# A change to a kernel

A Trainium2 kernel in raw Bass. Each change is traced through the code before it is run; then its result is given, and at the end why.

## The kernel

This version passes the check below. Parts that the changes do not touch are left out, as marked.

~~~python
from contextlib import ExitStack
import numpy as np
import concourse.bass as bass
# ... lines 4 to 9 stand in the diff
P = 128
SEQ = 64
TILES = 16
HEADS, HD = 16, 64
PAIRS = HEADS // 2
DEPTH = 6
WINDOW = 32
# ... lines 17 to 22 left out
def build(nc, a, out):
    ctx = ExitStack()
    with ctx:
        def sb(name, shape, dt=F32):
            return ctx.enter_context(nc.sbuf_tensor(name, shape, dt))
# ... lines 28 to 30 left out
        primed = []
        def sem(name, first=0):
            s = ctx.enter_context(nc.semaphore(name))
            if first:
                primed.append((s, first))
            return s
        k.x = sb("x_all", [P, TILES, P])
        k.y = sb("y_all", [P, TILES, P])
        k.ident = sb("ident", [P, P])
        k.shift = sb("shift", [P, P])
        k.ones = sb("ones", [1, P])
        k.onescol = sb("onescol", [P, 1])
        k.power = sb("power", [P, HEADS])
# ... lines 44 to 50 left out
        k.qT = sb("qT", [P, 2, PAIRS, P])
        k.kT = sb("kT", [P, 2, PAIRS, P])
        k.v2 = sb("v2", [P, 2, 2, 512])
        k.logit = sb("logit", [P, 2, HEADS, SEQ])
        k.prob = sb("prob", [P, 2, HEADS, SEQ])
        k.probT = sb("probT", [P, PAIRS, P])
        k.oT = sb("oT", [P, PAIRS, P])
        k.top = sb("top", [P, 2, HEADS])
        k.den = sb("den", [P, 2, HEADS])
        k.rden = sb("rden", [P, 2, HEADS])
        k.w0 = pb("w0", [P, 1024])
        k.w1 = pb("w1", [P, 1024])
        k.w2 = pb("w2", [P, 1024])
        k.pt = pb("pt", [P, 512])
        k.py = pb("py", [P, 512])
# ... lines 66 to 69 left out
        k.a_ty = k.a_ty.rearrange("p (h n) -> p h n", h=PAIRS)
        k.a_lo = sb("a_lo", [P, PAIRS])
        k.a_to0 = sb("a_to0", [P, PAIRS])
        k.a_to1 = sb("a_to1", [1, P])
        k.a_mask = sb("a_mask", [P, SEQ])
        k.b_wqkv = sb("b_wqkv", [P, 3072])
        k.b_wo = sb("b_wo", [P, PAIRS, P])
        k.b_scales = sb("b_scales", [P, 4 * HD])
        k.rope = sb("rope", [P, 4 * HD])
        k.rot = sb("rot", [P, 4, HD])
        k.band = sb("band", [P, SEQ])
        k.ytile = sb("ytile", [P, 2, P])
# ... lines 82 to 90 stand in the diff
        k.c_b2 = sb("c_b2", [1, P])
        k.xs = sb("xs", [P, 2, 4, P])
        k.xnT = sb("xnT", [P, 2, 512])
        k.gate = sb("gate", [P, 3, 512])
        k.hid = sb("hid", [P, 3, 512])
        k.stats4 = sb("stats4", [P, TILES, 6])
# ... lines 97 to 103 left out
        k.s_v = sb("s_v", [P, 2, 2, PAIRS, 2, 8])
        k.s_rows = sb("s_rows", [P, P])
        k.s_oT = sb("s_oT", [P, P])
        k.wmax = sb("wmax", [P, 4])
        k.wmaxT = sb("wmaxT", [4, 1])
        k.wdiag = sb("wdiag", [4, 4])
# ... lines 110 to 115 stand in the diff
        k.f_ws = sb("f_ws", [P, 1])
        k.f_bias = sb("f_bias", [P, P])
        k.f_scale = sb("f_scale", [P, TILES])
        k.f_rscale = sb("f_rscale", [P, TILES])
        k.m_proj = sb("m_proj", [P, 9, 4, P])
        k.m_bfc = sb("m_bfc", [P, 9, 4])
# ... lines 122 to 129 left out
        k.m_tri = sb("m_tri", [P, SEQ])
# ... lines 131 to 137 left out
        k.s_k8 = wide(k.straight).rearrange("p (s j n) -> p s j n", s=2, j=8)
        k.m_scaled = wide(k.xs).rearrange("p (s j n) -> p s j n", s=2, j=4)
        k.f_int, k.f_mag = (wide(k.sq)[:, i * P:(i + 1) * P].bitcast(mybir.dt.int32) for i in range(2))
        k.f_val, k.f_low = (wide(k.sq)[:, i * P:(i + 1) * P] for i in range(2, 4))
        k.f_q, k.f_qT = (k.prob[:, i, :, :].rearrange("p h n -> p (h n)").bitcast(BF16)
                         .rearrange("p (t n) -> p t n", n=P) for i in range(2))
        k.m_xT = k.qT[:, :, :, :].rearrange("p a h n -> p (a h n)").rearrange("p (q n) -> p q n", q=4)
        k.m_projT = k.kT[:, :, :, :].rearrange("p a h n -> p (a h n)")
        k.m_sq = k.logit[:, :, :, :].rearrange("p a h n -> p (a h n)")
        k.m_greater = k.sq[:, 0, :, :].rearrange("p h n -> p (h n)").rearrange("p (t m) -> p t m", t=TILES)
        k.m_equal = k.sq[:, 1, :, :].rearrange("p h n -> p (h n)").rearrange("p (t m) -> p t m", t=TILES)
        k.m_gateT = k.v2[0:9, :, :, :].rearrange("p a b n -> p (a b n)")
        k.m_hid = [b[:, :, :, :].rearrange("p a h n -> p (a h n)").rearrange("p (c n) -> p c n", c=4)
                   for b in (k.straight, k.turned)]
        k.loaded = sem("loaded")
# ... lines 153 to 159 stand in the diff
        k.k_psum = sem("k_psum", PHANTOM)
        k.v_psum = sem("v_psum", PHANTOM)
        k.qT_ready = sem("qT_ready", PHANTOM)
        k.kT_ready = sem("kT_ready", PHANTOM)
        k.v_ready = sem("v_ready", PHANTOM)
        k.s_psum = sem("s_psum", PHANTOM)
        k.masked = sem("masked", PHANTOM)
        k.top_ready = sem("top_ready", PHANTOM)
        k.shifted = sem("shifted", PHANTOM)
# ... lines 169 to 171 left out
        k.prob_ready = sem("prob_ready", PHANTOM)
        k.pT_psum = sem("pT_psum", PHANTOM)
        k.pT_ready = sem("pT_ready", PHANTOM)
        k.o_psum = sem("o_psum", PHANTOM)
        k.oT_ready = sem("oT_ready", PHANTOM)
        k.y_psum = sem("y_psum", PHANTOM)
        k.updated = sem("updated", PHANTOM)
        k.ctx_loaded = [sem("ctx_even"), sem("ctx_odd")]
        k.norm = Names()
        k.norm.stat = sem("norm_stat", PHANTOM)
        k.norm.mv = sem("norm_mv", PHANTOM)
        k.norm.eps = sem("norm_eps", PHANTOM)
        k.norm.rstd = sem("norm_rstd", PHANTOM)
        k.norm.normed = sem("norm_normed", PHANTOM)
# ... lines 186 to 189 left out
        k.all_normed = sem("all_normed")
        B = PHANTOM + TILES
        k.b_loaded = sem("b_loaded")
        k.rot_ready = sem("rot_ready")
        k.y_copied = sem("y_copied", B)
        k.half_shifted = sem("half_shifted", B)
        k.q_squared = sem("q_squared", B)
        k.k_squared = sem("k_squared", B)
        k.q_turned = sem("q_turned", B)
# ... lines 199 to 208 stand in the diff
        k.k_final = sem("k_final", B)
        k.qT_psum = sem("qT_psum", B)
        k.kT_psum = sem("kT_psum", B)
        k.c_loaded = sem("c_loaded")
        k.sh_psum = sem("sh_psum", PHANTOM)
        k.xs_low = sem("xs_low", PHANTOM)
# ... lines 215 to 226 left out
        k.y_done = sem("y_done", PHANTOM)
        k.d = Names()
        k.d.xT_psum = sem("small_xT_psum", PHANTOM)
        k.d.xT_ready = sem("small_xT_ready", PHANTOM)
        k.d.q_psum = sem("small_q_psum", PHANTOM)
        k.d.k_psum = sem("small_k_psum", PHANTOM)
        k.d.v_psum = sem("small_v_psum", PHANTOM)
        k.d.q_ready = sem("small_q_ready", PHANTOM)
        k.d.k8_ready = sem("small_k8_ready", PHANTOM)
        k.d.v_ready = sem("small_v_ready", PHANTOM)
        k.d.s_psum = sem("small_s_psum", PHANTOM)
        k.d.top = sem("small_top", PHANTOM)
        k.d.shifted = sem("small_shifted", PHANTOM)
# ... lines 240 to 242 left out
        k.d.pT_psum = sem("small_pT_psum", PHANTOM)
        k.d.pT_ready = sem("small_pT_ready", PHANTOM)
        k.d.o_psum = sem("small_o_psum", PHANTOM)
        k.d.rows = sem("small_rows", PHANTOM)
        k.d.o_turned = sem("small_o_turned", PHANTOM)
        k.d.oT_ready = sem("small_oT_ready", PHANTOM)
        k.d.y_psum = sem("small_y_psum", PHANTOM)
        k.d.updated = sem("small_updated", PHANTOM)
        k.quant = Names()
        k.quant.wmax = sem("quant_wmax")
        k.quant.turned = sem("quant_turned")
        k.quant.diag = sem("quant_diag")
        k.quant.spread = sem("quant_spread")
        k.quant.done = sem("quant_done")
# ... lines 257 to 259 left out
        k.f.turned = sem("fp8_turned")
        k.f.qT = sem("fp8_qT")
        k.f.product = sem("fp8_product")
        k.f.done = sem("fp8_done")
        k.e = []
        for n in (2, 3):
# ... lines 266 to 268 left out
            e.turned = sem(f"experts{n}_turned")
# ... lines 270 to 276 left out
            e.done = sem(f"experts{n}_done")
# ... lines 278 to 287 left out
        e.norm2 = sem("experts3_norm2")
        e.floor = sem("experts3_floor")
        e.rnorm = sem("experts3_rnorm")
# ... lines 291 to 293 left out
        out_psum, scaled, added = (sem("experts_" + name, PHANTOM) for name in ("out_psum", "scaled", "added"))
# ... lines 295 to 300 left out
        def _(sp):
            sync_program(nc, sp, k, a, out)
        @block.tensor
        def _(pe):
            tensor_program(nc, pe, k)
        @block.scalar
        def _(act):
            scalar_program(nc, act, k)
        @block.vector
        def _(dve):
            vector_program(nc, dve, k)
        @block.gpsimd
        def _(pool):
# ... lines 314 to 316 left out
def steps(eng, first, step):
    with eng.Fori(1, TILES - 2, 2) as t:
        step(first + t, 1, t)
        step(first + t + 1, 0, t + 1)
    step(first + (TILES - 1), 1, TILES - 1)
def tile(ap, t):
    return ap[:, t, :] if isinstance(t, int) else ap[:, bass.ds(t, 1), :].rearrange("p a n -> p (a n)")
def cross0_tensor(pe, k, first):
    def front(T, s):
# ... lines 326 to 346 left out
    def step(T, s, t):
        front(T, s)
        attend_tail_tensor(pe, k, T - 1, 1 - s, k.a_ty, k.a_to1, k.qT_ready)
        wait_apart(pe, k, k.qT_ready, T + 1)
        pe.wait_ge(k.kT_ready, T + 1)
        scores_tensor(pe, k, s)
# ... lines 353 to 358 left out
def wait_apart(eng, k, s, value):
    if not isinstance(value, int):
        eng.to_reg(value)
    eng.wait_ge(k.consts, 5)
    eng.wait_ge(s, value)
# ... lines 364 to 367 left out
def scores_tensor(pe, k, s):
    for h in range(PAIRS):
        for p in range(2):
            for b in range(2):
                r = slice(64 * p, 64 * p + 64)
                c = slice(64 * b, 64 * b + 64)
                mm = pe.matmul(k.w1[c, 512 * p + 64 * h:512 * p + 64 * h + 64], k.qT[r, s, h, c],
                               k.kT[r, s, h, c], start=True, stop=True)
    mm.then_inc(k.s_psum, 1)
def attend_tail_tensor(pe, k, T, s, w_out, b_out, w0_free, ahead=1):
# ... lines 378 to 380 left out
        mm = pe.transpose(k.w2[:, h * P:(h + 1) * P], k.prob[:, s, 2 * h:2 * h + 2, :].rearrange("p a m -> p (a m)"), k.ident[:, :])
# ... lines 382 to 395 left out
        mm = pe.matmul(k.py[:, 0:P], k.oT[:, h, :], w_out[:, h, :],
                       start=(h == 0), stop=(b_out is None and h == PAIRS - 1))
    if b_out is not None:
        mm = pe.matmul(k.py[:, 0:P], k.ones[0:1, :], b_out[0:1, :], start=False, stop=True)
    mm.then_inc(k.y_psum, 1)
def cross0_scalar(act, k, first):
    def front(T, s):
        act.wait_ge(k.xT_psum, T + 1)
        act.copy(k.xT[:, s, :], k.pt[:, 0:P]).then_inc(k.xT_ready, 1)
    def fill(T, s):
        act.wait_ge(k.k_psum, T + 1)
        act.copy(k.kT[:, s, :, :], k.w1[:, :]).then_inc(k.kT_ready, 1)
        act.wait_ge(k.v_psum, T + 1)
        act.copy(k.v2[:, s, :, :], k.w2[:, :]).then_inc(k.v_ready, 1)
    def step(T, s, t):
        front(T, s)
        exp_scalar(act, k, T - 1, 1 - s, 0.125)
        fill(T, s)
        probT_scalar(act, k, T - 1)
# ... lines 415 to 419 left out
def exp_scalar(act, k, T, s, scale):
    act.wait_ge(k.shifted, T + 1)
    act.activation(k.prob[:, s, :, :], k.logit[:, s, :, :], ACT.Exp, scale=scale).then_inc(k.exp_ready, 1)
def probT_scalar(act, k, T):
    act.wait_ge(k.pT_psum, T + 1)
    act.wait_ge(k.o_psum, T)
    act.copy(k.probT[:, :, :], k.w2[:, :]).then_inc(k.pT_ready, 1)
def softmax_shift_vector(dve, k, T, s, mask):
    dve.wait_ge(k.s_psum, T + 1)
    flat = k.logit[:, s, :, :]
    dve.tensor_tensor(flat.rearrange("p (h a) m -> p a h m", a=2),
                      k.w1[:, :].rearrange("p (a h m) -> p a h m", a=2, m=SEQ),
                      mask[:, None, None, :].broadcast_to([P, 2, PAIRS, SEQ]), ALU.add).then_inc(k.masked, 1)
    dve.wait_ge(k.masked, T + 1)
    dve.tensor_reduce(k.top[:, s, :], flat, AX.X, ALU.max).then_inc(k.top_ready, 1)
    dve.wait_ge(k.top_ready, T + 1)
    dve.tensor_tensor(flat, flat, k.top[:, s, :, None].broadcast_to([P, HEADS, SEQ]),
                      ALU.subtract).then_inc(k.shifted, 1)
def softmax_sum_vector(dve, k, T, s):
    dve.wait_ge(k.exp_ready, T + 1)
    dve.tensor_reduce(k.den[:, s, :], k.prob[:, s, :, :], AX.X,
                      ALU.add).then_inc(k.den_ready, 1)
    dve.wait_ge(k.den_ready, T + 1)
    dve.reciprocal(k.rden[:, s, :], k.den[:, s, :]).then_inc(k.rden_ready, 1)
def softmax_scale_gpsimd(pool, k, T, s):
    pool.wait_ge(k.rden_ready, T + 1)
    flat = k.prob[:, s, :, :]
    pool.tensor_tensor(flat, flat, k.rden[:, s, :, None].broadcast_to([P, HEADS, SEQ]),
                       ALU.mult).then_inc(k.prob_ready, 1)
# ... lines 449 to 455 left out
def rstd_gpsimd(pool, k, n, T, s):
    pool.wait_ge(n.mv, T + 1)
    pool.tensor_tensor(k.rstd[:, s, :], k.mv[:, s, 1:2], k.eps[:, 0:1], ALU.add).then_inc(n.eps, 1)
    pool.wait_ge(n.eps, T + 1)
    pool.tensor_tensor(k.rstd[:, s, :], k.rstd[:, s, :], k.power[:, 0:1], ALU.pow).then_inc(n.rstd, 1)
def cross0_vector(dve, k, first):
    def norm(T, s, t):
        rows = tile(k.x, t)
        stats_vector(dve, k, k.norm, T, s, rows)
        dve.wait_ge(k.xT_psum, T - 1)
        normalise_vector(dve, k, k.norm, T, s, rows, k.normed[:, s, :]).then_inc(k.norm.normed, 1)
    def q_bias(T, s):
        dve.wait_ge(k.q_psum, T + 1)
        dve.tensor_tensor(k.qT[:, s, :, :], k.w0[:, :].rearrange("p (h n) -> p h n", n=P),
                          k.a_lo[:, :, None].broadcast_to([P, PAIRS, P]), ALU.add).then_inc(k.qT_ready, 1)
    def tail(T, t):
        dve.wait_ge(k.o_psum, T + 1)
        dve.wait_ge(k.y_psum, T)
        dve.tensor_tensor(k.oT[:, :, :], k.w0[:, :].rearrange("p (h n) -> p h n", n=P),
                          k.a_to0[:, :, None].broadcast_to([P, PAIRS, P]), ALU.add).then_inc(k.oT_ready, 1)
        dve.wait_ge(k.y_psum, T + 1)
        dve.tensor_tensor(tile(k.x, t), tile(k.x, t), k.py[:, 0:P], ALU.add).then_inc(k.updated, 1)
    def step(T, s, t):
        norm(T, s, t)
        softmax_shift_vector(dve, k, T - 1, 1 - s, k.a_mask)
        q_bias(T, s)
        softmax_sum_vector(dve, k, T - 1, 1 - s)
        tail(T - 1, t - 1)
# ... lines 484 to 486 left out
    last = first + TILES - 1
# ... lines 488 to 490 left out
def cross0_gpsimd(pool, k, first):
    def step(T, s, t):
        rstd_gpsimd(pool, k, k.norm, T, s)
        softmax_scale_gpsimd(pool, k, T - 1, 1 - s)
    rstd_gpsimd(pool, k, k.norm, first, 0)
    steps(pool, first, step)
    softmax_scale_gpsimd(pool, k, first + TILES - 1, 1)
def fresh_vector(dve, k, n):
    with dve.Fori(0, TILES) as t:
# ... lines 500 to 505 left out
    for t in range(TILES):
        last = dve.tensor_scalar(k.y[:, t, :], k.x[:, t, :], k.mv4[:, t, 0:1], k.rstd4[:, t:t + 1],
                                 ALU.subtract, ALU.mult)
    last.then_inc(k.all_normed, 1)
def fresh_gpsimd(pool, k, n):
    pool.wait_ge(k.all_mv, n)
    pool.tensor_tensor(k.rstd4[:, :], k.mv4[:, :, 1], k.eps[:, 0:1].broadcast_to([P, TILES]),
                       ALU.add).then_inc(k.all_eps, 1)
# ... lines 514 to 676 stand in the diff
        pe.wait_ge(k.xnT_ready, Q)
        pe.matmul(k.pt[:, 0:256].rearrange("p (j d) -> p j d", j=4), k.shift[:, :], k.y[:, 4 * q:4 * q + 4, 64:P],
                  start=True, stop=True).then_inc(k.sh_psum, 1)
        pe.wait_ge(k.quad_normed, Q + 1)
        pe.wait_ge(k.xs_high, Q + 1)
        for j in range(4):
            mm = pe.transpose(k.pt[:, j * P:(j + 1) * P], k.xs[:, s, j, :], k.ident[:, :])
        mm.then_inc(k.quad_turned, 1)
    def hidden(Q, s):
        pe.wait_ge(k.xnT_ready, Q + 1)
        for c, (at, n) in enumerate(CHUNKS):
            w = (k.w0, k.w1, k.w2)[c]
# ... lines 689 to 692 left out
    def output(Q):
        pe.wait_ge(k.y_done, Q)
# ... lines 695 to 702 left out
    pe.wait_ge(k.updated, first + TILES)
# ... lines 704 to 709 left out
def gated_scalar(act, k, first, qfirst):
    def front(Q, q, s):
        act.wait_ge(k.quad_turned, Q - 1)
        act.copy(k.xs[:, s, :, 0:64], k.y[:, 4 * q:4 * q + 4, 0:64]).then_inc(k.xs_low, 1)
        act.wait_ge(k.sh_psum, Q + 1)
        act.copy(k.xs[:, s, :, 64:P], k.pt[:, 0:256].rearrange("p (j d) -> p j d", j=4)).then_inc(k.xs_high, 1)
# ... lines 716 to 721 left out
    act.wait_ge(k.updated, first + TILES)
# ... lines 723 to 728 left out
def gated_vector(dve, k, first, qfirst):
    def front(Q, q, s):
        dve.wait_ge(k.xs_low, Q + 1)
        dve.wait_ge(k.xs_high, Q + 1)
        for j in range(4):
            last = dve.bn_stats(k.stats4[:, 4 * s + j, :], k.xs[:, s, j, :])
        last.then_inc(k.quad_stat, 1)
        wait_apart(dve, k, k.quad_stat, Q + 1)
        for j in range(4):
            last = dve.bn_aggr(k.mv4[:, 4 * s + j, :], k.stats4[:, 4 * s + j, :])
        last.then_inc(k.quad_mv, 1)
        dve.wait_ge(k.quad_rstd, Q + 1)
        for j in range(4):
            last = dve.tensor_scalar(k.xs[:, s, j, :], k.xs[:, s, j, :], k.mv4[:, 4 * s + j, 0:1],
                                     k.rstd4[:, 4 * s + j:4 * s + j + 1], ALU.subtract, ALU.mult)
        last.then_inc(k.quad_normed, 1)
        dve.wait_ge(k.quad_turned, Q + 1)
        dve.tensor_scalar(k.xnT[:, s, :], k.pt[:, :], k.c_cols[:, 0:1], k.c_cols[:, 1:2],
                          ALU.mult, ALU.add).then_inc(k.xnT_ready, 1)
    def hidden(Q):
        for c, (at, n) in enumerate(CHUNKS):
            dve.wait_ge(k.gated, 3 * Q + (c + 1))
            dve.wait_ge(k.out_psum, Q)
            dve.scalar_tensor_tensor(out=k.hid[0:n, c, :], in0=(k.w0, k.w1, k.w2)[c][0:n, 512:1024],
                                     scalar=k.c_cols[0:n, 2 + c:3 + c], in1=k.gate[0:n, c, :],
                                     op0=ALU.add, op1=ALU.mult).then_inc(k.hid_ready, 1)
    def output(Q, q):
        dve.wait_ge(k.out_psum, Q + 1)
        rows = k.y[:, 4 * q:4 * q + 4, :].rearrange("p j n -> p (j n)")
        dve.tensor_tensor(rows, rows, k.py[:, :], ALU.add).then_inc(k.y_done, 1)
# ... lines 759 to 765 left out
def gated_gpsimd(pool, k, first, qfirst):
    for q in range(QUADS):
# ... lines 768 to 770 left out
        pool.tensor_tensor(r, k.mv4[:, 4 * s:4 * s + 4, 1], k.eps[:, 0:4], ALU.add).then_inc(k.quad_eps, 1)
        pool.wait_ge(k.quad_eps, Q + 1)
        pool.tensor_tensor(r, r, k.power[:, 0:4], ALU.pow).then_inc(k.quad_rstd, 1)
def small_tensor(pe, k, n):
    d, first = k.d, PHANTOM + TILES * n
    def front(T, s):
        pe.wait_ge(k.norm.normed, T + (TILES + 1))
        pe.wait_ge(d.v_ready, T)
        pe.transpose(k.pt[:, 0:P], k.normed[:, s, :], k.ident[:, :]).then_inc(d.xT_psum, 1)
        pe.wait_ge(k.ctx_loaded[s], 8 * (T - s - first) + (16 + 128 * (n + 1)))
        pe.wait_ge(d.oT_ready, T - 1)
        pe.matmul(k.w0[:, 512:512 + P], k.s_w[:, n, 1, :], k.ctxT[:, s, :], start=True, stop=True).then_inc(d.k_psum, 1)
        pe.wait_ge(d.xT_ready, T + 1)
        pe.wait_ge(d.rows, T - 1)
        pe.matmul(k.w0[:, 0:P], k.s_w[:, n, 0, :], k.xT[:, s, :], start=True, stop=True).then_inc(d.q_psum, 1)
        for p in range(2):
            for b in range(2):
                mm = pe.matmul(k.pt[64 * p:64 * p + 64, 64 * b:64 * b + 64], k.ctxT[:, s, 64 * b:64 * b + 64],
                               k.s_w[:, n, 2, 64 * p:64 * p + 64], start=True, stop=True)
        mm.then_inc(d.v_psum, 1)
    def scores(T, s):
# ... lines 792 to 800 left out
    def tail(T, s, ahead=1):
# ... lines 802 to 821 left out
    def step(T, s, t):
        front(T, s)
        tail(T - 1, 1 - s)
        scores(T, s)
# ... lines 826 to 829 left out
def small_scalar(act, k, n, scale):
    d, first = k.d, PHANTOM + TILES * n
    def front(T, s):
        act.wait_ge(d.xT_psum, T + 1)
        act.copy(k.xT[:, s, :], k.pt[:, 0:P]).then_inc(d.xT_ready, 1)
        act.wait_ge(d.q_psum, T + 1)
        act.activation(k.s_qT[:, s, :], k.w0[:, 0:P], ACT.Identity, bias=k.s_cols[:, n, 0:1]).then_inc(d.q_ready, 1)
        act.wait_ge(d.v_psum, T + 1)
        for p in range(2):
            last = act.copy(k.s_v[64 * p:64 * p + 64, s, :, :, p, :],
                            k.pt[64 * p:64 * p + 64, 0:P].rearrange("p (b h d) -> p b h d", b=2, d=8))
        last.then_inc(d.v_ready, 1)
# ... lines 842 to 844 left out
    def tail(T):
        act.wait_ge(d.pT_psum, T + 1)
        act.wait_ge(d.o_psum, T)
        act.copy(k.probT[:, :, :], k.w2[:, :]).then_inc(d.pT_ready, 1)
        act.wait_ge(d.o_turned, T + 1)
        act.wait_ge(d.y_psum, T)
        act.activation(k.s_oT[:, :], k.w0[:, 512:512 + P], ACT.Identity,
                       bias=k.s_cols[:, n, 2:3]).then_inc(d.oT_ready, 1)
    def step(T, s, t):
        exp(T - 1, 1 - s)
        front(T, s)
        tail(T - 1)
    front(first, 0)
    steps(act, first, step)
    last = first + TILES - 1
    exp(last, 1)
    tail(last)
def small_vector(dve, k, n):
    d, first = k.d, PHANTOM + TILES * n
    def norm(T, s, t):
        rows = tile(k.x, t)
        stats_vector(dve, k, k.norm, T + TILES, s, rows)
        dve.wait_ge(d.xT_psum, T - 1)
        normalise_vector(dve, k, k.norm, T + TILES, s, rows, k.normed[:, s, :]).then_inc(k.norm.normed, 1)
# ... lines 869 to 885 left out
    def tail(T, s, t):
        dve.wait_ge(d.o_psum, T + 1)
        dve.wait_ge(d.rden, T + 1)
        dve.wait_ge(d.o_turned, T)
        dve.tensor_tensor(k.s_rows[:, :].rearrange("p (h d) -> p h d", d=8),
                          k.w0[:, 0:P].rearrange("p (h d) -> p h d", d=8),
                          k.rden[:, s, :, None].broadcast_to([P, HEADS, 8]), ALU.mult).then_inc(d.rows, 1)
        dve.wait_ge(d.y_psum, T + 1)
        dve.tensor_tensor(tile(k.x, t), tile(k.x, t), k.py[:, 0:P], ALU.add).then_inc(d.updated, 1)
    def step(T, s, t):
        softmax(T - 1, 1 - s)
        norm(T, s, t)
        keys(T, s)
        total(T - 1, 1 - s)
        tail(T - 1, 1 - s, t - 1)
# ... lines 901 to 903 left out
    last = first + TILES - 1
# ... lines 905 to 907 left out
def small_gpsimd(pool, k, n):
    first = PHANTOM + TILES * n
    def step(T, s, t):
        rstd_gpsimd(pool, k, k.norm, T + TILES, s)
# ... lines 912 to 945 left out
def fp8_vector(dve, k):
# ... lines 947 to 962 left out
    for t in range(TILES):
# ... lines 964 to 966 left out
        last = dve.scalar_tensor_tensor(out=k.x[:, t, :], in0=w[:, (t % 8) * P:(t % 8 + 1) * P],
# ... lines 968 to 970 left out
def fp8_tensor(pe, k):
    f, turned = k.f, k.w0[:, :].bitcast(BF16)
# ... lines 973 to 975 left out
        mm = pe.transpose(turned[:, t * P:(t + 1) * P], k.f_q[:, t, :], k.ident16[:, :])
# ... lines 977 to 982 left out
        mm = pe.matmul(w[:, (t % 8) * P:(t % 8 + 1) * P], k.f_qT[:, t, :], k.f_w[:, :], start=True, stop=True)
        if t % 8 == 7:
            mm.then_inc(f.product, 1)
def fp8_scalar(act, k):
    f, turned = k.f, k.w0[:, :].bitcast(BF16)
# ... lines 988 to 1053 left out
        mm = pe.transpose(w[0:ne, (t % 8) * P:(t % 8 + 1) * P], k.m_gate[:, t, 0:ne], k.ident[:, :])
# ... lines 1055 to 1062 left out
        mm = pe.matmul(w[:, (t % 8) * P:(t % 8 + 1) * P], k.m_gateT[0:ne, t * P:(t + 1) * P], k.m_brow[0:ne, :],
                       start=True, stop=True)
# ... lines 1065 to 1151 left out
def experts_gpsimd(pool, k, e, ne, similar):
# ... lines 1153 to 1161 left out
    with pool.Fori(0, QUADS) as q:
        for i in range(ne):
# ... lines 1164 to 1167 left out
            pool.tensor_tensor(rows, rows, k.m_scaled[:, i % 2, :, :], ALU.add).then_inc(e.added, 1)
# ... lines 1169 to 1182 left out
def load_local(sp, k, a, d):
    row = (lambda x: x[d]) if isinstance(d, int) else (lambda x: x[bass.ds(d, 1)].rearrange("a p n -> p (a n)"))
    sp.dma_start(k.b_wqkv[:, :], row(a["b_wqkv"])).then_inc(k.b_loaded, 16)
    sp.dma_start(k.b_wo[:, :, :].rearrange("p h n -> p (h n)"), row(a["b_wo"])).then_inc(k.b_loaded, 16)
# ... lines 1187 to 1196 left out
def small_ctx(sp, k, a, n):
    first, ctx = PHANTOM + TILES * n, a["ctxT"]
    before = (k.v_psum, PHANTOM + TILES) if n == 0 else (k.d.v_psum, first)
    for s in range(2):
        sp.wait_ge(*before)
        sp.dma_start(k.ctxT[:, s, :], ctx[s, :, :]).then_inc(k.ctx_loaded[s], 16)
    with sp.Fori(2, TILES - 1, 2) as t:
        for s in range(2):
            sp.wait_ge(k.d.v_psum, t + s + (first - 1))
# ... lines 1206 to 1218 left out
def sync_program(nc, sp, k, a, out):
    first = PHANTOM
# ... lines 1221 to 1227 left out
    with sp.Fori(2, TILES - 1, 2) as t:
        for s in range(2):
            sp.wait_ge(k.v_psum, t + s + first - 1)
            sp.dma_start(k.ctxT[:, s, :], ctx[bass.ds(t + s, 1), :, :].rearrange("a p n -> p (a n)")
                         ).then_inc(k.ctx_loaded[s], 16)
    sp.wait_ge(k.updated, PHANTOM + TILES)
    load_experts(sp, k, a, 2, k.e[0], 9)
    with sp.Fori(1, DEPTH) as d:
        sp.wait_ge(k.updated, d * TILES + (PHANTOM + TILES))
        load_local(sp, k, a, d)
        sp.wait_ge(k.y_done, d * QUADS + PHANTOM)
# ... lines 1239 to 1241 left out
    sp.wait_ge(k.e[0].done, 2)
    load_experts(sp, k, a, 3, k.e[1], 8)
    small_ctx(sp, k, a, 2)
    sp.wait_ge(k.e[1].done, 2)
    sp.dma_start(out.rearrange("(t p) d -> p t d", p=P), k.x[:, :, :]).then_inc(k.stored, 16)
    sp.wait_ge(k.stored, 16)
def tensor_program(nc, pe, k):
    pe.wait_ge(k.loaded, 16 * N_LOADS)
    pe.wait_ge(k.consts, 5)
# ... lines 1251 to 1255 left out
    pe.wait_ge(k.y_done, PHANTOM + DEPTH * QUADS)
    small_tensor(pe, k, 0)
    fp8_tensor(pe, k)
    pe.wait_ge(k.f.done, 1)
# ... lines 1260 to 1262 left out
    pe.wait_ge(k.d.updated, PHANTOM + 2 * TILES)
# ... lines 1264 to 1266 left out
    pe.wait_ge(experts2.done, 2)
    quantise_tensor(pe, k)
    small_tensor(pe, k, 2)
    pe.wait_ge(experts3.loaded, 16 * EXPERT3_LOADS)
    pe.wait_ge(k.d.updated, PHANTOM + 3 * TILES)
    experts_prelude_tensor(pe, k, experts3, True)
    experts_tensor(pe, k, experts3, 8)
    experts_bias_tensor(pe, k, experts3, 8)
def scalar_program(nc, act, k):
# ... lines 1276 to 1282 stand in the diff
    fp8_scalar(act, k)
    small_scalar(act, k, 1, 1.0)
    experts_scalar(act, k, k.e[0], 9, False, ACT.Gelu_apprx_tanh)
    small_scalar(act, k, 2, 8 ** -0.5)
    experts_scalar(act, k, k.e[1], 8, True, ACT.Gelu)
def vector_program(nc, dve, k):
    dve.memset(k.ones[:, :], 1.0).then_inc(k.consts, 1)
    dve.memset(k.sT[:, :, :], 0.0).then_inc(k.consts, 1)
    dve.memset(k.s_v[:, :, :, :, :, :], 0.0)
    dve.memset(k.m_gate[:, :, 8:9], 1.0)
# ... lines 1293 to 1298 stand in the diff
    def run(first, qfirst):
        local_vector(dve, k, first)
        gated_vector(dve, k, first, qfirst)
    layers(dve, run)
    dve.wait_ge(k.y_done, PHANTOM + DEPTH * QUADS)
    dve.tensor_tensor(k.x[:, :, :], k.x[:, :, :], k.y[:, :, :], ALU.add).then_inc(k.x_done, 1)
    dve.wait_ge(k.x_done, 1)
    small_vector(dve, k, 0)
    dve.wait_ge(k.d.updated, PHANTOM + TILES)
# ... lines 1308 to 1311 left out
    dve.wait_ge(k.d.updated, PHANTOM + 2 * TILES)
# ... lines 1313 to 1316 left out
    dve.wait_ge(k.d.updated, PHANTOM + 3 * TILES)
    fresh_vector(dve, k, 4)
    experts_vector(dve, k, k.e[1], 8, True)
def gpsimd_program(nc, pool, k):
    pool.memset(k.ident[:, :], 0.0).then_inc(k.powers, 1)
    pool.memset(k.power[:, :], -0.5).then_inc(k.powers, 1)
    pool.memset(k.eps[:, :], EPS).then_inc(k.powers, 1)
    pool.wait_ge(k.powers, 3)
    pool.affine_select(out=k.ident[:, :], in_=k.ident[:, :], compare_op=ALU.not_equal, fill=1.0, base=0,
                       pattern=[[-1, P]], channel_multiplier=1).then_inc(k.consts, 1)
    pool.wait_ge(k.consts, 4)
# ... lines 1328 to 1336 stand in the diff
    fresh_gpsimd(pool, k, 2)
    small_gpsimd(pool, k, 1)
    fresh_gpsimd(pool, k, 3)
    experts_gpsimd(pool, k, k.e[0], 9, False)
    small_gpsimd(pool, k, 2)
    fresh_gpsimd(pool, k, 4)
    experts_gpsimd(pool, k, k.e[1], 8, True)
def tables():
    f = np.float32
    half = np.arange(0, HD, 2, dtype=f)
    t = np.arange(SEQ, dtype=f)
    angle = t[:, None] * (f(1.0) / f(10000.0) ** (half / f(HD)))[None, :]
    base = (half + f(0.4 * HD)) / f(1.4 * HD)
    grow = base[None, :] ** ((t - SEQ // 2) / (WINDOW // 2))[:, None]
# ... lines 1351 to 1353 left out
    i, j = np.arange(SEQ)[:, None], np.arange(SEQ)[None, :]
    band = np.where((i < j) | (i > j + WINDOW), f(-1e30), f(0)).astype(f)
    shift = np.eye(P, k=1, dtype=f)
# ... lines 1357 to 1360 left out
def layout(i):
# ... lines 1362 to 1380 left out
    w2 = np.zeros((DEPTH, 3 * P, P), np.float32)
# ... lines 1382 to 1402 left out
    both = (lambda routed, shared: np.concatenate([routed, shared[None]]))
# ... lines 1404 to 1427 left out
~~~

## The check

Each version is built for the chip and then run in the instruction-level simulator with its race detector on. The run must end, and the outputs must be finite and agree with the reference within bounds. A version can fail by a data race, a semaphore race, a deadlock, NaN or inf, wrong values, a read of memory that it has not written, or a refusal by the build. The simulator fills memory that was never written with NaN and refuses most reads of bytes that still belong to an earlier tile.

## Change 1, to the kernel above

~~~diff
--- before.py
+++ after.py
@@ -4,6 +4,7 @@
 from concourse import mybir
 F32 = mybir.dt.float32
 BF16 = mybir.dt.bfloat16
+I32 = mybir.dt.int32
 ALU = mybir.AluOpType
 ACT = mybir.ActivationFunctionType
 AX = mybir.AxisListType
@@ -82,9 +83,11 @@
         k.sT = sb("sT", [P, 2, P])
         k.straight = sb("straight", [P, 2, HEADS, HD])
         k.turned = sb("turned", [P, 2, HEADS, HD])
+        k.straights = [k.straight, sb("straight_odd", [P, 2, HEADS, HD])]
         k.sq = sb("sq", [P, 2, HEADS, HD])
         k.norm2 = sb("norm2", [P, 2, HEADS])
-        k.rnorm = sb("rnorm", [P, 2, HEADS])
+        k.newton = sb("newton", [P, 2, HEADS])
+        k.rnorms = sb("rnorms", [P, 2, 2, HEADS])
         k.c_w1 = sb("c_w1", [P, 2 * HID])
         k.c_w2 = sb("c_w2", [P, 3, P])
         k.c_cols = sb("c_cols", [P, 8])
@@ -110,6 +113,7 @@
         k.ones4 = sb("ones4", [4, P])
         k.wstep = sb("wstep", [P, 4])
         k.wrstep = sb("wrstep", [P, 4])
+        k.band16 = sb("band16", [P, SEQ], BF16)
         k.ident16 = sb("ident16", [P, P], BF16)
         k.f_bytes = sb("f_bytes", [P, P], mybir.dt.uint8)
         k.f_w = sb("f_w", [P, P], BF16)
@@ -153,7 +157,7 @@
         k.stored = sem("stored")
         k.consts = sem("consts")
         k.powers = sem("powers")
-        k.primed = sem("primed")
+        k.band_ready = sem("band_ready")
         k.xT_psum = sem("xT_psum", PHANTOM)
         k.xT_ready = sem("xT_ready", PHANTOM)
         k.q_psum = sem("q_psum", PHANTOM)
@@ -199,10 +203,7 @@
         k.k_turned = sem("k_turned", B)
         k.q_norm2 = sem("q_norm2", B)
         k.k_norm2 = sem("k_norm2", B)
-        k.q_floor = sem("q_floor", B)
-        k.k_floor = sem("k_floor", B)
-        k.q_rnorm = sem("q_rnorm", B)
-        k.k_rnorm = sem("k_rnorm", B)
+        k.newton_step = sem("newton_step", NEWTON * B)
         k.q_added = sem("q_added", B)
         k.k_added = sem("k_added", B)
         k.q_final = sem("q_final", B)
@@ -514,163 +515,249 @@
     pool.wait_ge(k.all_eps, n)
     pool.tensor_tensor(k.rstd4[:, :], k.rstd4[:, :], k.power[:, 0:1].broadcast_to([P, TILES]),
                        ALU.pow).then_inc(k.all_rstd, 1)
+BEHIND = 3
+def local_steps(eng, first, step):
+    def single(i):
+        step(first + i, i % 2, i, [0 <= i + n < TILES for n in (2, 1, 0, -1, -2, -3)])
+    every = [True] * 6
+    for i in range(3):
+        single(i)
+    with eng.Fori(3, TILES - 4, 2) as t:
+        step(first + t, 1, t, every)
+        step(first + t + 1, 0, t + 1, every)
+    for i in range(TILES - 3, TILES + BEHIND):
+        single(i)
 def local_tensor(pe, k, first):
-    def front(T, s):
+    def step(T, s, t, has):
+        _, after, this, before, before2, before3 = has
+        if this:
+            pe.wait_ge(k.half_shifted, T + 1)
+            if before2:
+                pe.wait_ge(k.qT_ready, T - 1)
+            elif before:
+                pe.wait_ge(k.q_turned, T)
+            for c in range(2):
+                mm = pe.matmul(k.w0[:, 512 * c:512 * c + 512], k.sT[:, s, :], k.b_wqkv[:, 512 * c:512 * c + 512],
+                               start=True, stop=True)
+            mm.then_inc(k.q_psum, 1)
+        if before3:
+            pe.wait_ge(k.oT_ready, T - 2)
+            pe.wait_ge(k.updated, T - 3)
+            for h in range(PAIRS):
+                mm = pe.matmul(k.py[:, 0:P], k.oT[:, h, :], k.b_wo[:, h, :], start=(h == 0), stop=(h == PAIRS - 1))
+            mm.then_inc(k.y_psum, 1)
+        if this:
+            if before2:
+                pe.wait_ge(k.shifted, T - 1)
+            elif before:
+                pe.wait_ge(k.k_turned, T)
+            for c in range(2):
+                mm = pe.matmul(k.w1[:, 512 * c:512 * c + 512], k.sT[:, s, :],
+                               k.b_wqkv[:, 1024 + 512 * c:1536 + 512 * c], start=True, stop=True)
+            mm.then_inc(k.k_psum, 1)
+        if before:
+            if before2 and not before3:
+                wait_apart(pe, k, k.v_ready, T - 1)
+            for b in range(2):
+                for p in range(2):
+                    mm = pe.matmul(k.w2[64 * p:64 * p + 64, 512 * b:512 * b + 512],
+                                   k.sT[:, 1 - s, 64 * b:64 * b + 64], k.b_wqkv[:, 2048 + 512 * p:2560 + 512 * p],
+                                   start=True, stop=True)
+            mm.then_inc(k.v_psum, 1)
+        if after:
+            turn_y(T + 1, 1 - s)
+        if before:
+            if this:
+                pe.wait_ge(k.q_turned, T + 1)
+            else:
+                pe.wait_ge(k.qT_ready, T - 1)
+            pe.wait_ge(k.q_final, T)
+            for h in range(PAIRS):
+                mm = pe.transpose(k.w0[:, h * P:(h + 1) * P],
+                                  k.straights[1 - s][:, 0, 2 * h:2 * h + 2, :].rearrange("p a d -> p (a d)"), k.ident[:, :])
+            mm.then_inc(k.qT_psum, 1)
+        if before2:
+            if before:
+                pe.wait_ge(k.v_ready, T)
+            pe.wait_ge(k.prob_ready, T - 1)
+            for h in range(PAIRS):
+                mm = pe.transpose(k.w2[:, h * P:(h + 1) * P],
+                                  k.prob[:, s, 2 * h:2 * h + 2, :].rearrange("p a m -> p (a m)"), k.ident[:, :])
+            mm.then_inc(k.pT_psum, 1)
+        if before:
+            if this:
+                pe.wait_ge(k.k_turned, T + 1)
+            else:
+                pe.wait_ge(k.shifted, T - 1)
+            pe.wait_ge(k.k_final, T)
+            for h in range(PAIRS):
+                mm = pe.transpose(k.w1[:, h * P:(h + 1) * P],
+                                  k.straights[1 - s][:, 1, 2 * h:2 * h + 2, :].rearrange("p a d -> p (a d)"), k.ident[:, :])
+            mm.then_inc(k.kT_psum, 1)
+        if before2:
+            wait_apart(pe, k, k.pT_ready, T - 1)
+            for n in range(PAIRS):
+                for p in range(2):
+                    h = (n + 4 * p) % PAIRS
+                    for b in range(2):
+                        r = slice(64 * p, 64 * p + 64)
+                        mm = pe.matmul(k.w2[r, h * P + 64 * b:h * P + 64 * b + 64],
+                                       k.v2[r, s, b, 64 * h:64 * h + 64], k.probT[r, h, 64 * b:64 * b + 64],
+                                       start=True, stop=True)
+            mm.then_inc(k.o_psum, 1)
+        if before:
+            wait_apart(pe, k, k.kT_ready, T)
+            pe.wait_ge(k.qT_ready, T)
+            for p in range(2):
+                r = slice(64 * p, 64 * p + 64)
+                for b in range(2):
+                    pe.matmul(k.w1[64 * b:64 * b + 64, 512 * p:512 * p + 512], k.ident16[r, r],
+                              k.band16[r, None, :].broadcast_to([SEQ, PAIRS, SEQ]), start=True, stop=False,
+                              skip_group_check=True)
+            for h in range(PAIRS):
+                for p in range(2):
+                    for b in range(2):
+                        r = slice(64 * p, 64 * p + 64)
+                        c = slice(64 * b, 64 * b + 64)
+                        mm = pe.matmul(k.w1[c, 512 * p + 64 * h:512 * p + 64 * h + 64], k.qT[r, 1 - s, h, c],
+                                       k.kT[r, 1 - s, h, c], start=False, stop=True, skip_group_check=True)
+            mm.then_inc(k.s_psum, 1)
+    def turn_y(T, s):
         pe.wait_ge(k.y_copied, T + 1)
         pe.wait_ge(k.half_shifted, T)
         pe.transpose(k.pt[:, 0:P], k.ytile[:, s, :], k.ident[:, :]).then_inc(k.xT_psum, 1)
-        pe.wait_ge(k.half_shifted, T + 1)
-        pe.wait_ge(k.oT_ready, T - 1)
-        for c in range(2):
-            mm = pe.matmul(k.w0[:, 512 * c:512 * c + 512], k.sT[:, s, :], k.b_wqkv[:, 512 * c:512 * c + 512],
-                           start=True, stop=True)
-        mm.then_inc(k.q_psum, 1)
-        pe.wait_ge(k.masked, T)
-        for c in range(2):
-            mm = pe.matmul(k.w1[:, 512 * c:512 * c + 512], k.sT[:, s, :],
-                           k.b_wqkv[:, 1024 + 512 * c:1536 + 512 * c], start=True, stop=True)
-        mm.then_inc(k.k_psum, 1)
-        pe.wait_ge(k.kT_ready, T)
-        for b in range(2):
-            for p in range(2):
-                mm = pe.matmul(k.w2[64 * p:64 * p + 64, 512 * b:512 * b + 512],
-                               k.sT[:, s, 64 * b:64 * b + 64], k.b_wqkv[:, 2048 + 512 * p:2560 + 512 * p],
-                               start=True, stop=True)
-        mm.then_inc(k.v_psum, 1)
-    def turn(T, s):
-        pe.wait_ge(k.q_final, T + 1)
-        pe.wait_ge(k.k_turned, T + 1)
-        pe.wait_ge(k.k_squared, T + 1)
-        for h in range(PAIRS):
-            mm = pe.transpose(k.w1[:, h * P:(h + 1) * P],
-                              k.straight[:, 0, 2 * h:2 * h + 2, :].rearrange("p a d -> p (a d)"), k.ident[:, :])
-        mm.then_inc(k.qT_psum, 1)
-        pe.wait_ge(k.k_final, T + 1)
-        pe.wait_ge(k.v_ready, T + 1)
-        pe.wait_ge(k.pT_ready, T)
-        for h in range(PAIRS):
-            mm = pe.transpose(k.w2[:, h * P:(h + 1) * P],
-                              k.straight[:, 1, 2 * h:2 * h + 2, :].rearrange("p a d -> p (a d)"), k.ident[:, :])
-        mm.then_inc(k.kT_psum, 1)
-        wait_apart(pe, k, k.qT_ready, T + 1)
-        pe.wait_ge(k.kT_ready, T + 1)
-        scores_tensor(pe, k, s)
-    def step(T, s, t):
-        front(T, s)
-        local_w0_free(T + 1)
-        attend_tail_tensor(pe, k, T - 1, 1 - s, k.b_wo, None, k.q_turned)
-        turn(T, s)
-    def local_w0_free(value):
-        pe.wait_ge(k.q_squared, value)
+    pe.wait_ge(k.band_ready, 1)
     pe.wait_ge(k.b_loaded, B_LOADS * (first - PHANTOM))
-    front(first, 0)
-    turn(first, 0)
-    steps(pe, first, step)
-    attend_tail_tensor(pe, k, first + (TILES - 1), 1, k.b_wo, None, k.q_turned, ahead=0)
-def local_scalar(act, k, first):
-    def front(T, s):
+    turn_y(first, 0)
+    local_steps(pe, first, step)
+def local_scalar(act, k, first, qfirst):
+    def copy_y(T, s, t):
+        act.copy(k.ytile[:, s, :], tile(k.y, t)).then_inc(k.y_copied, 1)
+    def shift(T, s):
         act.wait_ge(k.xT_psum, T + 1)
-        act.wait_ge(k.v_psum, T - 1)
         act.copy(k.sT[0:64, s, :], k.pt[0:64, 0:P])
         act.copy(k.sT[64:P, s, :].rearrange("p (b n) -> p b n", b=2)[:, :, 1:SEQ],
                  k.pt[64:P, 0:P].rearrange("p (b n) -> p b n", b=2)[:, :, 0:SEQ - 1]).then_inc(k.half_shifted, 1)
-    def fill(T, s):
-        act.wait_ge(k.q_psum, T + 1)
-        act.wait_ge(k.q_norm2, T)
-        act.activation(k.sq[:, 0, :, :], k.w0[:, :], ACT.Square).then_inc(k.q_squared, 1)
-        act.wait_ge(k.k_psum, T + 1)
-        act.wait_ge(k.k_norm2, T)
-        act.activation(k.sq[:, 1, :, :], k.w1[:, :], ACT.Square).then_inc(k.k_squared, 1)
-        act.wait_ge(k.v_psum, T + 1)
-        act.copy(k.v2[:, s, :, :], k.w2[:, :]).then_inc(k.v_ready, 1)
-    def tail(T):
-        probT_scalar(act, k, T)
-        act.wait_ge(k.o_psum, T + 1)
-        act.wait_ge(k.y_psum, T)
-        act.copy(k.oT[:, :, :], k.w0[:, :]).then_inc(k.oT_ready, 1)
-    def turned(T, s):
-        act.wait_ge(k.qT_psum, T + 1)
-        act.copy(k.qT[:, s, :, :], k.w1[:, :]).then_inc(k.qT_ready, 1)
-        act.wait_ge(k.kT_psum, T + 1)
-        act.copy(k.kT[:, s, :, :], k.w2[:, :]).then_inc(k.kT_ready, 1)
-    def step(T, s, t):
-        front(T, s)
-        exp_scalar(act, k, T - 1, 1 - s, 8.0)
-        fill(T, s)
-        tail(T - 1)
-        turned(T, s)
-    front(first, 0)
-    fill(first, 0)
-    turned(first, 0)
-    steps(act, first, step)
-    last = first + (TILES - 1)
-    exp_scalar(act, k, last, 1, 8.0)
-    tail(last)
+    def step(T, s, t, has):
+        after2, after, this, before, before2, _ = has
+        if this:
+            act.wait_ge(k.q_psum, T + 1)
+            act.wait_ge(k.q_norm2, T)
+            act.activation(k.sq[:, 0, :, :], k.w0[:, :], ACT.Square).then_inc(k.q_squared, 1)
+        if before2:
+            exp_scalar(act, k, T - 2, s, 8.0)
+        if this:
+            act.wait_ge(k.k_psum, T + 1)
+            act.wait_ge(k.k_norm2, T)
+            act.activation(k.sq[:, 1, :, :], k.w1[:, :], ACT.Square).then_inc(k.k_squared, 1)
+        if before:
+            act.wait_ge(k.v_psum, T)
+            act.copy(k.v2[:, 1 - s, :, :], k.w2[:, :]).then_inc(k.v_ready, 1)
+        if after:
+            shift(T + 1, 1 - s)
+        if after2:
+            copy_y(T + 2, s, t + 2)
+        if before:
+            act.wait_ge(k.qT_psum, T)
+            act.copy(k.qT[:, 1 - s, :, :], k.w0[:, :]).then_inc(k.qT_ready, 1)
+        if before2:
+            act.wait_ge(k.pT_psum, T - 1)
+            act.copy(k.probT[:, :, :], k.w2[:, :]).then_inc(k.pT_ready, 1)
+        if before:
+            act.wait_ge(k.kT_psum, T)
+            act.copy(k.kT[:, 1 - s, :, :], k.w1[:, :]).then_inc(k.kT_ready, 1)
+        if before2:
+            act.wait_ge(k.o_psum, T - 1)
+            act.copy(k.oT[:, :, :], k.w2[:, :]).then_inc(k.oT_ready, 1)
+    act.wait_ge(k.all_normed, 1)
+    act.wait_ge(k.y_done, qfirst)
+    copy_y(first, 0, 0)
+    copy_y(first + 1, 1, 1)
+    shift(first, 0)
+    local_steps(act, first, step)
+NEWTON = 11
 def local_vector(dve, k, first):
-    def rotate(T, i, w, turned, squared, norm2):
+    def rotate(T, s, i, w, turned, squared, transposed, added):
         dve.wait_ge(squared, T + 1)
-        dve.wait_ge(k.qT_psum if i == 0 else k.kT_psum, T)
+        dve.wait_ge(transposed, T - 1)
         heads = w[:, :].rearrange("p (h d) -> p h d", d=HD)
-        dve.tensor_tensor(k.straight[:, i, :, :], heads,
+        dve.tensor_tensor(k.straights[s][:, i, :, :], heads,
                           k.rot[:, 2 * i, None, :].broadcast_to([P, HEADS, HD]), ALU.mult)
+        dve.wait_ge(added, T)
         half = HD // 2
         for to, of in ((slice(0, half), slice(half, HD)), (slice(half, HD), slice(0, half))):
             last = dve.tensor_tensor(k.turned[:, i, :, to], heads[:, :, of],
                                      k.rot[:, 2 * i + 1, None, to].broadcast_to([P, HEADS, half]), ALU.mult)
         last.then_inc(turned, 1)
-        dve.tensor_reduce(k.norm2[:, i, :], k.sq[:, i, :, :], AX.X, ALU.add).then_inc(norm2, 1)
-    def q_rotate(T):
-        rotate(T, 0, k.w0, k.q_turned, k.q_squared, k.q_norm2)
-    def k_rotate(T):
-        rotate(T, 1, k.w1, k.k_turned, k.k_squared, k.k_norm2)
-    def tail(T, t):
-        dve.wait_ge(k.y_psum, T + 1)
-        dve.tensor_tensor(tile(k.y, t), tile(k.y, t), k.py[:, 0:P], ALU.add).then_inc(k.updated, 1)
-    def step(T, s, t):
-        softmax_shift_vector(dve, k, T - 1, 1 - s, k.band)
-        q_rotate(T)
-        softmax_sum_vector(dve, k, T - 1, 1 - s)
-        k_rotate(T)
-        tail(T - 1, t - 1)
+    def reciprocal_norms(T, s):
+        m, u = k.norm2[:, :, :], k.newton[:, :, :]
+        r = k.rnorms[:, s, :, :]
+        dve.wait_ge(k.q_norm2, T + 1)
+        dve.wait_ge(k.k_norm2, T + 1)
+        dve.tensor_scalar(m, m, 1e-24, None, ALU.max).then_inc(k.newton_step, 1)
+        done = T * NEWTON + 1
+        dve.wait_ge(k.newton_step, done)
+        dve.tensor_scalar(r.bitcast(I32), m.bitcast(I32), -0.5, float(0x5f3759df), ALU.mult,
+                          ALU.add).then_inc(k.newton_step, 1)
+        for n in range(3):
+            dve.wait_ge(k.newton_step, T * NEWTON + (2 + 3 * n))
+            dve.tensor_tensor(u, r, r, ALU.mult).then_inc(k.newton_step, 1)
+            dve.wait_ge(k.newton_step, T * NEWTON + (3 + 3 * n))
+            dve.scalar_tensor_tensor(out=u, in0=u, scalar=-0.5, in1=m, op0=ALU.mult,
+                                     op1=ALU.mult).then_inc(k.newton_step, 1)
+            dve.wait_ge(k.newton_step, T * NEWTON + (4 + 3 * n))
+            dve.scalar_tensor_tensor(out=r, in0=u, scalar=1.5, in1=r, op0=ALU.add,
+                                     op1=ALU.mult).then_inc(k.newton_step, 1)
+    def step(T, s, t, has):
+        _, _, this, _, before2, before3 = has
+        if before2:
+            scores = k.w1[:, :].rearrange("p (a h m) -> p h a m", a=2, m=SEQ)
+            by_pair = (lambda ap: ap.rearrange("p (h a) -> p h a", a=2))
+            dve.wait_ge(k.s_psum, T - 1)
+            dve.tensor_reduce(by_pair(k.top[:, s, :]), scores, AX.X, ALU.max).then_inc(k.top_ready, 1)
+            dve.wait_ge(k.top_ready, T - 1)
+            dve.tensor_tensor(k.logit[:, s, :, :].rearrange("p (h a) m -> p h a m", a=2), scores,
+                              by_pair(k.top[:, s, :])[:, :, :, None].broadcast_to([P, PAIRS, 2, SEQ]),
+                              ALU.subtract).then_inc(k.shifted, 1)
+        if this:
+            rotate(T, s, 0, k.w0, k.q_turned, k.q_squared, k.qT_psum, k.q_added)
+        if before2:
+            softmax_sum_vector(dve, k, T - 2, s)
+        if this:
+            rotate(T, s, 1, k.w1, k.k_turned, k.k_squared, k.kT_psum, k.k_added)
+        if before3:
+            dve.wait_ge(k.y_psum, T - 2)
+            dve.tensor_tensor(tile(k.y, t - 3), tile(k.y, t - 3), k.py[:, 0:P], ALU.add).then_inc(k.updated, 1)
+        if this:
+            for i, norm2 in enumerate((k.q_norm2, k.k_norm2)):
+                dve.tensor_reduce(k.norm2[:, i, :], k.sq[:, i, :, :], AX.X, ALU.add).then_inc(norm2, 1)
+            reciprocal_norms(T, s)
     dve.wait_ge(k.b_loaded, B_LOADS * (first - PHANTOM))
     dve.tensor_tensor(k.rot[:, :, :].rearrange("p a d -> p (a d)"), k.rope[:, :], k.b_scales[:, :],
                       ALU.mult).then_inc(k.rot_ready, 1)
     dve.wait_ge(k.rot_ready, (first - PHANTOM) // TILES)
-    q_rotate(first)
-    k_rotate(first)
-    steps(dve, first, step)
-    last = first + (TILES - 1)
-    softmax_shift_vector(dve, k, last, 1, k.band)
-    softmax_sum_vector(dve, k, last, 1)
-    tail(last, TILES - 1)
-def local_gpsimd(pool, k, first, qfirst):
-    def copy(T, s, t):
-        wait_apart(pool, k, k.xT_psum, T - 1)
-        pool.tensor_copy(k.ytile[:, s, :], tile(k.y, t)).then_inc(k.y_copied, 1)
-    def finish(T, i, turned, norm2, floor, rnorm, added, final):
-        wait_apart(pool, k, norm2, T + 1)
-        pool.tensor_scalar(k.rnorm[:, i, :], k.norm2[:, i, :], 1e-24, None, ALU.max).then_inc(floor, 1)
-        pool.wait_ge(floor, T + 1)
-        pool.tensor_tensor(k.rnorm[:, i, :], k.rnorm[:, i, :], k.power[:, :], ALU.pow).then_inc(rnorm, 1)
+    local_steps(dve, first, step)
+def local_gpsimd(pool, k, first):
+    def norm(T, s, i, added, final):
+        pool.wait_ge(added, T + 1)
+        pool.tensor_tensor(k.straights[s][:, i, :, :], k.straights[s][:, i, :, :],
+                           k.rnorms[:, s, i, :, None].broadcast_to([P, HEADS, HD]), ALU.mult).then_inc(final, 1)
+    def add(T, s, i, turned, added):
         pool.wait_ge(turned, T + 1)
-        pool.tensor_tensor(k.straight[:, i, :, :], k.straight[:, i, :, :], k.turned[:, i, :, :],
+        pool.tensor_tensor(k.straights[s][:, i, :, :], k.straights[s][:, i, :, :], k.turned[:, i, :, :],
                            ALU.add).then_inc(added, 1)
-        pool.wait_ge(added, T + 1)
-        pool.wait_ge(rnorm, T + 1)
-        pool.tensor_tensor(k.straight[:, i, :, :], k.straight[:, i, :, :],
-                           k.rnorm[:, i, :, None].broadcast_to([P, HEADS, HD]), ALU.mult).then_inc(final, 1)
-    def both(T):
-        finish(T, 0, k.q_turned, k.q_norm2, k.q_floor, k.q_rnorm, k.q_added, k.q_final)
-        finish(T, 1, k.k_turned, k.k_norm2, k.k_floor, k.k_rnorm, k.k_added, k.k_final)
-    def step(T, s, t):
-        copy(T, s, t)
-        softmax_scale_gpsimd(pool, k, T - 1, 1 - s)
-        both(T)
-    pool.wait_ge(k.y_done, qfirst)
-    copy(first, 0, 0)
-    both(first)
-    steps(pool, first, step)
-    softmax_scale_gpsimd(pool, k, first + (TILES - 1), 1)
+    def step(T, s, t, has):
+        _, _, this, before, before2, _ = has
+        if before:
+            pool.wait_ge(k.newton_step, T * NEWTON)
+            norm(T - 1, 1 - s, 0, k.q_added, k.q_final)
+            norm(T - 1, 1 - s, 1, k.k_added, k.k_final)
+        if before2:
+            softmax_scale_gpsimd(pool, k, T - 2, s)
+        if this:
+            add(T, s, 0, k.q_turned, k.q_added)
+            add(T, s, 1, k.k_turned, k.k_added)
+    local_steps(pool, first, step)
 QUADS = TILES // 4
 def gated_tensor(pe, k, first, qfirst):
     def front(Q, q, s):
@@ -1276,7 +1363,7 @@
     act.wait_ge(k.consts, 5)
     cross0_scalar(act, k, PHANTOM)
     def run(first, qfirst):
-        local_scalar(act, k, first)
+        local_scalar(act, k, first, qfirst)
         gated_scalar(act, k, first, qfirst)
     layers(act, run)
     small_scalar(act, k, 0, 8 ** -0.5)
@@ -1293,6 +1380,7 @@
     dve.memset(k.onescol[:, :], 1.0)
     dve.memset(k.ones4[:, :], 1.0).then_inc(k.consts, 1)
     dve.wait_ge(k.loaded, 16 * N_LOADS)
+    dve.tensor_copy(k.band16[:, :], k.band[:, :]).then_inc(k.band_ready, 1)
     cross0_vector(dve, k, PHANTOM)
     dve.wait_ge(k.updated, PHANTOM + TILES)
     fresh_vector(dve, k, 1)
@@ -1328,9 +1416,8 @@
     pool.tensor_copy(k.ident16[:, :], k.ident[:, :]).then_inc(k.consts, 1)
     cross0_gpsimd(pool, k, PHANTOM)
     fresh_gpsimd(pool, k, 1)
-    pool.wait_ge(k.all_normed, 1)
     def run(first, qfirst):
-        local_gpsimd(pool, k, first, qfirst)
+        local_gpsimd(pool, k, first)
         gated_gpsimd(pool, k, first, qfirst)
     layers(pool, run)
     small_gpsimd(pool, k, 0)
~~~

### Trace

1. Hunks in order. (a) `I32` alias. (b) `straights` (two buffers; odd one 2·16·64·4 = 8192 bytes), `newton`, `rnorms` replacing `rnorm`. (c) `band16` in BF16. (d) semaphore `primed` out, `band_ready` in. (e) floor/rnorm semaphores out, `newton_step` in, first value `NEWTON * B`. (f) `local_steps`, a pipeline over six tiles; the local tensor, scalar, vector and gpsimd programs rewritten: w0, w1, w2, pt, py, `ytile`, `sT`, `sq`, `turned`, `norm2`, `rnorms`, `logit`, `prob`, `probT`, `oT`. (g) `local_scalar` takes `qfirst`. (h) DVE writes `band16`. (i) the `all_normed` wait leaves GPSIMD for ACT.

2. Loop. `Fori(3, TILES - 4, 2)` gives t = 3, 5, 7, 9, 11, thus steps 3 to 12; singles do 0..2 and 13..18. At i=0 the list is [T,T,T,F,F,F]; at 13 the `after2` tile is 15; at 16 `this` is false and `before` true; at 18 only `before3`. Each tile passes each stage once, with parity i % 2 throughout.

3. Do `newton_step` values fit? First T is B = PHANTOM+16, primed at 11·B. Per tile: floor 1, seed 1, 3·3 = 9, total 11. Waits are 11T+1, then 2,3,4 / 5,6,7 / 8,9,10, each naming the preceding producer. GPSIMD at step T waits `T * NEWTON`, which is tile T-1 complete. `NEWTON` is module level and known when `build` runs. Counts agree.

4. Are the numerics right? The seed is 0x5f3759df − bits/2 in fp32 arithmetic; the Trainium skill's Vector page says integer operands are converted and exact only below 2^24, so some low bits are lost, harmless for a seed. Then u=r², u=−0.5·u·m, r=(u+1.5)·r: the inverse square root step, three times. With m ≥ 1e-24, r² is about 1e24, finite.

5. w0. PE writes q(T), then transposes of q(T-1). q(T) waits `qT_ready` T-1, so tile T-2 was copied out; q(T-1) was read under `q_turned`, waited one step earlier. The transposes wait `q_turned` T+1, and DVE waited `squared` first, so the ACT read is over too. At i=1 the branch waits `q_turned` T; at i=16 `qT_ready` T-1. Closed at both ends.

6. w1. k(T) waits `shifted` T-1, the last read of scores(T-2). Transposes wait `k_turned` T+1 (at i=16 `shifted` T-1). Scores wait `kT_ready` T. Both DVE reads of scores precede `shifted` in order.

7. w2. v(T-1) follows the `oT_ready` T-2 wait in the y block; at i=2 `wait_apart(pe, k, k.v_ready, T - 1)` serves, as no o exists yet. pT waits `v_ready` T, o waits `pT_ready` T-1. At i=17 the w2 contents are o(T-3), already waited through `oT_ready`.

8. Could the o matmuls put two row tiles in one bank and quadrant? Row tile p writes partitions 64p, so quadrants differ; moreover h=(n+4p)%8 puts p=0 and p=1 in opposite banks. In scores, bank p is written only by row tile p, band matmul included.

9. The band accumulation: `start=True` on [64, 512] clears bank p for b's two quadrants; all eight score blocks then add with `start=False`. The next `start=True` for p or b touches another bank or other quadrants. The operands are both bf16; band value −1e30 is finite in bf16. Does the 2-D output against a moving view [64, 8, 64] build? Both hold 512 elements and 64 partitions; the builder's shape rule is not settled by the printed lines, and the gated matmul does rearrange its output. This stays a small risk.

10. `straights[s]`, `rnorms[s]`, `turned`. DVE at tile T waits `transposed` T-1 (PE finished tile T-2, same parity) and `added` T (add of T-1). On GPSIMD, norm(T-2) is issued before add(T-1) in the same step, and each core takes its partitions in order, so completion of add implies norm's reads are over. The seed of `rnorms[s]` comes after those waits. Across layers, tile 15's norm uses parity 1 while the new first tile uses parity 0.

11. `ytile`, `sT`, `pt`. ACT waits `xT_psum` T+1 in `shift(T)` before `copy_y(T+2)` overwrites that slot. `shift(T+1)` overwrites `sT[1-s]` after the `v_psum` T wait, and v(T-1) is its last reader in PE order. `turn_y(T+1)` waits `half_shifted` T+1, so pt is read.

12. `prob`, `probT`, `oT`, `sq`, `logit`. exp(T-2) overwrites prob(T-4), whose `pT_psum` ACT waited for two steps before. probT(T-2) follows `pT_psum` T-1, behind o(T-3) in PE order. oT(T-2) follows `o_psum` T-1, behind y(T-3). Square waits `q_norm2` T. logit was released by `exp_ready`.

13. Deadlock, middle trip. DVE begins with scores(T-2), from PE step T-1; q rotate needs ACT's first square and add(T-1); sum needs exp, which only needs `shifted`; k rotate needs the k square, whose k(T) needs `shifted`. GPSIMD norm(T-1) needs last step's Newton. PE qT(T-1) needs `q_turned` T+1 and `q_final`; pT needs scale(T-2), after sum. No cycle.

14. Layer entry. PE's first q has only `half_shifted`, but ACT passes `all_normed` and `y_done` qfirst before `copy_y`. These imply DVE and ACT finished with w0, w1, w2, pt and py. `y` tiles are complete likewise. Removing the GPSIMD wait costs nothing: GPSIMD no longer reads `y`.

15. First writes. `band16` is written after `loaded`, and PE waits `band_ready` 1; `ident16` is under `consts` 5. `masked` stops counting after cross0, and no printed later line waits on it. Whether left-out lines use `k.primed` or `k.rnorm` cannot be seen. SBUF grows about 8.6 KB; the total cannot be formed from the printed lines, another residual risk.

16. Weighing: no ordering, count or value fault was met. The riskiest new access is the reuse of `straights[s]` and `rnorms[s]`, closed by `dve.wait_ge(added, T)` and `dve.wait_ge(transposed, T - 1)`. What remains is build refusal over space or the broadcast operand. The forecast is a pass.

Verdict before the run: it passes the check (chance of passing: 80 in 100).

### Result

The version passed the check.

## Why change 1 passed

A near version failed with a semaphore race:

~~~text
SemaphoreRace: DVE (I-4787) increments semaphore 102:consts from 5 to 6 and is not ordered after Pool (I-6783)'s wait for it >= 4, which can be met by Pool (I-6779) (incremented it to 4) and also by this update: on hardware the wait may pass after either.
~~~

From that version to this one:

~~~diff
--- before.py
+++ after.py
@@ -158,5 +158,5 @@
         k.consts = sem("consts")
         k.powers = sem("powers")
-        k.primed = sem("primed")
+        k.band_ready = sem("band_ready")
         k.xT_psum = sem("xT_psum", PHANTOM)
         k.xT_ready = sem("xT_ready", PHANTOM)
@@ -535,4 +535,6 @@
             if before2:
                 pe.wait_ge(k.qT_ready, T - 1)
+            elif before:
+                pe.wait_ge(k.q_turned, T)
             for c in range(2):
                 mm = pe.matmul(k.w0[:, 512 * c:512 * c + 512], k.sT[:, s, :], k.b_wqkv[:, 512 * c:512 * c + 512],
@@ -548,4 +550,6 @@
             if before2:
                 pe.wait_ge(k.shifted, T - 1)
+            elif before:
+                pe.wait_ge(k.k_turned, T)
             for c in range(2):
                 mm = pe.matmul(k.w1[:, 512 * c:512 * c + 512], k.sT[:, s, :],
@@ -553,4 +557,6 @@
             mm.then_inc(k.k_psum, 1)
         if before:
+            if before2 and not before3:
+                wait_apart(pe, k, k.v_ready, T - 1)
             for b in range(2):
                 for p in range(2):
@@ -564,4 +570,6 @@
             if this:
                 pe.wait_ge(k.q_turned, T + 1)
+            else:
+                pe.wait_ge(k.qT_ready, T - 1)
             pe.wait_ge(k.q_final, T)
             for h in range(PAIRS):
@@ -580,4 +588,6 @@
             if this:
                 pe.wait_ge(k.k_turned, T + 1)
+            else:
+                pe.wait_ge(k.shifted, T - 1)
             pe.wait_ge(k.k_final, T)
             for h in range(PAIRS):
@@ -617,5 +627,5 @@
         pe.wait_ge(k.half_shifted, T)
         pe.transpose(k.pt[:, 0:P], k.ytile[:, s, :], k.ident[:, :]).then_inc(k.xT_psum, 1)
-    pe.wait_ge(k.consts, 6)
+    pe.wait_ge(k.band_ready, 1)
     pe.wait_ge(k.b_loaded, B_LOADS * (first - PHANTOM))
     turn_y(first, 0)
@@ -1371,5 +1381,5 @@
     dve.memset(k.ones4[:, :], 1.0).then_inc(k.consts, 1)
     dve.wait_ge(k.loaded, 16 * N_LOADS)
-    dve.tensor_copy(k.band16[:, :], k.band[:, :]).then_inc(k.consts, 1)
+    dve.tensor_copy(k.band16[:, :], k.band[:, :]).then_inc(k.band_ready, 1)
     cross0_vector(dve, k, PHANTOM)
     dve.wait_ge(k.updated, PHANTOM + TILES)
~~~

The deciding place is the one-time copy that fills `band16`: which semaphore it raises.

In the passing version `consts` has exactly five increments: DVE's `ones`, `sT` and `ones4` memsets, Pool's `affine_select`, and Pool's `ident16` copy. Pool's `pool.wait_ge(k.consts, 4)` therefore needs all three DVE increments plus `affine_select`; no other set can reach 4. `wait_ge(k.consts, 5)` likewise needs all five.

The near version ended the copy with `.then_inc(k.consts, 1)`, a sixth increment that waits only for `loaded`. Four DVE increments can then reach 4 without `affine_select`. The message names this: the DVE update "from 5 to 6" is not ordered after Pool's wait for 4, which either increment can meet. A wait must not be satisfiable by an alternative increment that is ordered neither after the wait nor after the increments that the wait counts; the message reports such a case.

Here `.then_inc(k.band_ready, 1)` gives the copy its own semaphore with a single increment, and PE's `pe.wait_ge(k.band_ready, 1)` can be met by nothing else. It also orders the `band16` write before the band matmuls.

The near version's sum could also let a wait for 5 pass before the `ident16` copy finishes; not run on its own. The five waits added under `elif`, `else` and `if before2 and not before3` in the printed diff guard bank reuse at the pipeline's ends; the message says nothing of them.

On a chip. No chip run of this version is shown, and a pass in the simulator leaves that open.

The trace in hindsight. The forecast was right. The step nearest the deciding point is 15, which pairs the `band16` write with `band_ready` and `ident16` with `consts` 5. It checks only that the data is written first; it does not ask whether the new DVE increment could meet another wait, which is what the near version failed on. Steps 5 to 7 cover the special waits at i=1, 2 and 16, except that step 6 leaves out the `k_turned` T wait that guards w1 at i=1; steps 10 to 13 cover the reuse and deadlock risks.

The result settles the open doubts of steps 9 and 15: the broadcast moving operand builds, SBUF has room for the 8576 added bytes, and no left-out line needs `k.primed` or `k.rnorm`. Step 14 rested partly on left-out lines of the gated block.

To carry over. When a change adds a producer of a start-up constant, count every increment of the semaphore it raises and check whether any existing lower wait can now be met without the increment it was meant for; a separate semaphore with one increment avoids this.
